# A change to a kernel

A Trainium2 kernel in Tile for eight cores. Each change is traced through the code before it is run; then its result is given, and at the end why.

## The inputs

From the reference program:

~~~python
kernel_name = 'mk_hybrid_d1_jaxref_r4_b17724'
~~~

The reference program's inputs, by name, type and shape, before any split over the cores:

~~~text
L0_attn_a_x: bfloat16 [4, 2048, 256]
L0_attn_a_Wq: bfloat16 [256, 256]
L0_attn_a_Wk: bfloat16 [256, 256]
L0_attn_a_Wv: bfloat16 [256, 256]
L0_attn_a_Wo: bfloat16 [256, 256]
L0_attn_b_Wq: bfloat16 [256, 256]
L0_attn_b_bq: bfloat16 [256]
L0_attn_b_Wk: bfloat16 [256, 256]
L0_attn_b_bk: bfloat16 [256]
L0_attn_b_Wv: bfloat16 [256, 256]
L0_attn_b_bv: bfloat16 [256]
L0_ffn_W_r: bfloat16 [256, 256]
L0_ffn_W_k: bfloat16 [256, 256]
L0_ffn_W_v: bfloat16 [256, 256]
L0_ffn_mu_r: bfloat16 [256]
L0_ffn_mu_k: bfloat16 [256]
~~~

## The kernel

This version passes the check below.

~~~python
import numpy as np
from contextlib import ExitStack
import concourse.bass as bass
import concourse.tile as tile
from concourse import mybir
from concourse.libnrt import CoreAddress
from concourse.replica_groups import get_dma_mask_from_physical, logical_to_physical_core_id
AF = mybir.ActivationFunctionType
ALU = mybir.AluOpType
AX = mybir.AxisListType
f32 = mybir.dt.float32
i32 = mybir.dt.int32
bf = mybir.dt.bfloat16
POOL = mybir.EngineType.Pool
D = 256
T = 2048
NB = 16
EPS = 1e-5
NEG = -30000.0
WARM = 176
def input_shard_spec():
    ab = ("core_a", "core_b")
    return {
        "L0_attn_a_x": (ab, None, None),
        "L0_attn_a_Wq": ("hbm", None),
        "L0_attn_a_Wk": ("hbm", None),
        "L0_attn_a_Wv": ("hbm", None),
    }
def _bf16(a):
    import ml_dtypes
    return np.asarray(a, dtype=ml_dtypes.bfloat16)
def _tables():
    pos = np.arange(T)
    rows = np.stack([np.ones(T), (pos // 8) * 8, pos % 8]).astype(np.float32)
    sel = np.zeros((8, 3, 2, 256), np.float32)
    for r in range(8):
        g = r & 1
        for i in range(8):
            slope = np.float64(2.0) ** (-8.0 * (8 * g + i + 1) / 16)
            slope = np.float64(np.float32(slope))
            parts = []
            rem = slope
            for _ in range(3):
                p = np.float64(_bf16(rem))
                parts.append(p)
                rem = rem - p
            c0 = (i // 4) * 128 + (i % 4) * 32
            for k, p in enumerate(parts):
                sel[r, 0, 0, c0 + 16 + 2 * k] = p
                sel[r, 0, 0, c0 + 17 + 2 * k] = p
                sel[r, 1, 0, c0 + 22 + 2 * k] = -1
                sel[r, 2, 0, c0 + 23 + 2 * k] = -1
                sel[r, 1, 1, c0 + 16 + 2 * k] = 1
                sel[r, 2, 1, c0 + 17 + 2 * k] = 1
                sel[r, 0, 1, c0 + 22 + 2 * k] = p
                sel[r, 0, 1, c0 + 23 + 2 * k] = p
            sel[r, 0, 1, c0 + 28] = 1
    csel = np.zeros((128, 128), np.float32)
    for j in range(4):
        csel[32 * j : 32 * j + 16, 32 * j + 28] = -0.5
    p = np.arange(128)[:, None]
    j = np.arange(128)[None]
    band = np.where(np.abs(j - p) <= 64, 0.0, NEG)
    edge = np.zeros((128, 64), np.float32)
    k = np.arange(64)[:, None]
    q = np.arange(64)[None]
    edge[:64] = np.where(q >= k, 0.0, NEG)
    edge[64:] = np.where(q <= k, 0.0, NEG)
    diag = np.where(p > j, NEG, 0.0)
    tabs = np.concatenate([np.eye(128), diag, diag.T, csel, band, edge], axis=1)
    return rows, sel, tabs
def kernel(tc, ins, outs):
    nc = tc.nc
    with ExitStack() as es:
        const = es.enter_context(tc.sbuf_pool(name="const", bufs=1))
        _build(tc, nc, ins, outs[0], es, const)
def _build(tc, nc, ins, out, es, const):
    rows, sel, tabs = _tables()
    pid = nc.sync.partition_id()
    wk = es.enter_context(tc.sbuf_pool(name="wk", bufs=2))
    pp = es.enter_context(tc.sbuf_pool(name="pp", bufs=4))
    ps_s = es.enter_context(tc.psum_pool(name="ps_s", bufs=1))
    ps_a = es.enter_context(tc.psum_pool(name="ps_a", bufs=2))
    ps_m = es.enter_context(tc.psum_pool(name="ps_m", bufs=2))
    def mm(o, l, r, start=True, stop=True, **kw):
        return nc.tensor.matmul(o, l, r, start=start, stop=stop, skip_group_check=True, **kw)
    def ctile(shape, dt, name, tag=None):
        return const.tile(shape, dt, name=name, tag=tag or name)
    def misc(shape, dt, name):
        return ps_m.tile(shape, dt, name=name, tag="misc")
    V, S, G = nc.vector, nc.scalar, nc.gpsimd
    sbig = ps_s.tile([128, 4, 2, 256], f32, name="sbig")
    pend = []
    count = [0]
    def step(emit_s, emit_pv):
        half = count[0] % 2
        count[0] += 1
        pend.append((emit_pv, emit_s(half)))
        if len(pend) > 2:
            return drain(1)
    def drain(n=None):
        last = None
        for _ in range(len(pend) if n is None else n):
            f, st = pend.pop(0)
            last = f(st)
        return last
    x_in = ins["L0_attn_a_x"]
    xr = x_in[0].rearrange("(n p) d -> p n d", p=128)
    x_tm = ctile([128, NB, D], bf, "x_tm", "tA")
    wnat = ctile([128, 3, D], bf, "wnat")
    tabt = ctile([128, tabs.shape[1]], bf, "tabt")
    tabh = nc.inline_tensor(np.ascontiguousarray(_bf16(tabs)), name="tb_tabs")
    prow = ctile([3, T], bf, "prow")
    prh = nc.inline_tensor(_bf16(rows), name="tb_prow")
    selh = nc.inline_tensor(_bf16(sel.reshape(24, 512)), name="tb_sel")
    selt = ctile([3, 2, 256], bf, "selt")
    nc.sync.dma_start(out=x_tm[:, 0:2, :], in_=xr[:, 0:2, :])
    nc.scalar.dma_start(out=x_tm[:, 2:4, :], in_=xr[:, 2:4, :])
    nc.gpsimd.dma_start(out=tabt[:], in_=tabh[:, :])
    for i, nm in enumerate(["Wq", "Wk", "Wv"]):
        [nc.sync, nc.scalar, nc.sync][i].dma_start(out=wnat[:, i, :], in_=ins["L0_attn_a_" + nm][:, :])
    nc.scalar.dma_start(out=prow[:], in_=prh[:, :])
    nc.sync.dma_start(out=selt[:].rearrange("a b c -> a (b c)"), in_=selh[bass.ds(pid * 3, 3), :])
    for i in range(1, 4):
        nc.scalar.dma_start(out=x_tm[:, 4 * i : 4 * i + 4, :], in_=xr[:, 4 * i : 4 * i + 4, :])
    ident = tabt[:, 0:128]
    mneg = tabt[:, 128:256]
    mnegT = tabt[:, 256:384]
    cselt = tabt[:, 384:512]
    maskt = tabt[:, 512:704]
    mhalf = ctile([128, 4], f32, "mhalf")
    G.memset(mhalf[:], -0.5)
    def ln_blocks(src, n, dst, tag):
        mv = wk.tile([128, 4, 2], f32, name="mv" + tag)
        st = wk.tile([128, 4, 6], f32, name="st" + tag)
        rs = wk.tile([128, 4], f32, name="rs" + tag)
        for i in range(n):
            V.bn_stats(st[:, i, :], src(i))
            V.bn_aggr(mv[:, i, :], st[:, i, :])
        ve = wk.tile([128, 4], f32, name="ve" + tag)
        G.tensor_scalar(ve[:, 0:n], mv[:, 0:n, 1], EPS, None, ALU.add)
        G.tensor_tensor(rs[:, 0:n], ve[:, 0:n], mhalf[:, 0:n], ALU.pow)
        for i in range(n):
            V.tensor_scalar(dst(i), src(i), mv[:, i, 0:1], rs[:, i : i + 1], ALU.subtract, ALU.mult)
    wTp = ctile([128, 2, 2, 256], bf, "wTp")
    wvT = ctile([128, 2, 128], bf, "wvT")
    G.memset(wTp[:], 0.0)
    for c in range(2):
        pt = misc([128, 3, 128], bf, "ptw")
        for i in range(3):
            nc.tensor.transpose(pt[:, i, :], wnat[:, i, c * 128 : (c + 1) * 128], ident)
        dq = wTp[:, c, 0, :].rearrange("p (h e) -> p h e", e=32)[:, :, 0:16]
        dk = wTp[:, c, 1, :].rearrange("p (h e) -> p h e", e=32)[:, :, 0:16]
        S.mul(dq, pt[:, 0, :].rearrange("p (h e) -> p h e", e=16), 0.25)
        S.copy(dk, pt[:, 1, :].rearrange("p (h e) -> p h e", e=16))
        S.copy(wvT[:, c, :], pt[:, 2, :])
    xnT = ctile([128, 2, T], bf, "xnT", "tX")
    QTb = ctile([128, 2, T], bf, "QTb", "tQ")
    QTa = ctile([128, 2, T], bf, "QTa")
    KTa = ctile([128, 2, T], bf, "KTa")
    Vaug = ctile([128, NB, 8, 32], bf, "Vaug")
    mpad = ctile([128, 2, 128], bf, "mpad")
    yl = [ctile([128, 2, 7, 128], bf, "yl0"), ctile([128, 2, 4, 128], bf, "yl1")]
    xl = [ctile([128, 7, D], bf, "xl0"), ctile([128, 4, D], bf, "xl1")]
    gath = ctile([128, 4, NB, D], bf, "gath")
    G.memset(mpad[:], 0.0)
    G.memset(Vaug[:, :, :, 16:32], 1.0)
    G.memset(yl[0][:], 0.0)
    G.memset(yl[1][:], 0.0)
    G.memset(gath[:], 0.0)
    cc = es.enter_context(
        tc.collective(replica_groups=[list(range(8))], shared_outs=[yl[0][:], yl[1][:], gath[:]], sems=4))
    sem_y = cc.sems[0:2]
    sem_g = cc.sems[2:4]
    def send(arm, target, dst, src, sem):
        base = arm.logical - arm.logical % 8
        ph = logical_to_physical_core_id(base + target)
        pa = CoreAddress.from_physical(ph)
        mask = get_dma_mask_from_physical(arm.pa.phys, ph)
        cc.remote_dma(dst, src, remote_sem=sem, pid=pa.pnc, routing_id=pa.rid, dma_engine_mask=mask)
    def increments(arm, sender, target):
        base = arm.logical - arm.logical % 8
        a = logical_to_physical_core_id(base + sender)
        b = logical_to_physical_core_id(base + target)
        return bin(get_dma_mask_from_physical(a, b)).count("1")
    def true_max(b, gr):
        w = 128 * (b + 1)
        bs = slice(128 * b, 128 * b + 128)
        col = mpad[:, gr, :].rearrange("p (h e) -> p h e", e=32)[:, :, 28:29]
        for k0 in range(0, w, 256):
            kw = min(256, w - k0)
            half = count[0] % 2
            count[0] += 1
            for j in range(4):
                r = slice(32 * j, 32 * j + 32)
                mm(sbig[:, j, half, 0:kw], QTb[r, gr, bs], KTa[r, gr, k0 : k0 + kw], tile_position=(32 * j, 0))
            if k0 + kw == w:
                for j in range(4):
                    mm(sbig[:, j, half, kw - 128 : kw], ident, mnegT, start=False)
            if k0 == 0:
                V.tensor_reduce(col, sbig[:, :, half, 0:kw], AX.X, ALU.max, negate=True)
            else:
                m2 = wk.tile([128, 4, 1], bf, name="m2")
                V.tensor_reduce(m2[:], sbig[:, :, half, 0:kw], AX.X, ALU.max, negate=True)
                V.tensor_tensor(col, col, m2[:], ALU.min)
        pc = misc([128, 128], f32, "pcm")
        mm(pc[:], mpad[:, gr, :], ident)
        V.tensor_tensor(QTa[:, gr, bs], pc[:], QTb[:, gr, bs], ALU.add)
    def proj(t):
        sl = slice(512 * t, 512 * t + 512)
        xn = wk.tile([128, 4, D], bf, name="xn")
        ln_blocks(lambda i: x_tm[:, 4 * t + i, :], 4, lambda i: xn[:, i, :], "a")
        for c in range(2):
            pt = misc([128, 512], bf, "ptx")
            for i in range(4):
                nc.tensor.transpose(pt[:, i * 128 : (i + 1) * 128], xn[:, i, c * 128 : (c + 1) * 128], ident)
            V.tensor_copy(xnT[:, c, sl], pt[:])
        for gr in range(2):
            gs = slice(128 * gr, 128 * gr + 128)
            pk = misc([128, 512], f32, "pk")
            for c in range(2):
                mm(pk[:], wTp[:, c, 1, gs], xnT[:, c, sl], start=c == 0, stop=False)
            mm(pk[:], selt[:, 1, gs], prow[:, sl], start=False)
            S.copy(KTa[:, gr, sl], pk[:])
            pq = misc([128, 512], f32, "pq")
            for c in range(2):
                mm(pq[:], wTp[:, c, 0, gs], xnT[:, c, sl], start=c == 0, stop=False)
            mm(pq[:], selt[:, 0, gs], prow[:, sl], start=False)
            S.copy(QTb[:, gr, sl], pq[:])
            P1 = wk.tile([128, 512], bf, name="P1")
            P2 = wk.tile([128, 512], bf, name="P2")
            V.tensor_tensor(P1[:], QTb[:, gr, sl], KTa[:, gr, sl], ALU.mult)
            V.scalar_tensor_tensor(P2[:], QTb[:, gr, sl], 4.0, QTb[:, gr, sl], ALU.mult, ALU.mult)
            pc = misc([128, 512], f32, "pc")
            mm(pc[:], cselt, P1[:], stop=False)
            mm(pc[:], cselt, P2[:], start=False)
            lo = 256 if t == 0 else 0
            V.tensor_tensor(QTa[:, gr, 512 * t + lo : 512 * t + 512], pc[:, lo:512],
                            QTb[:, gr, 512 * t + lo : 512 * t + 512], ALU.add)
            if t == 0:
                for b in range(2):
                    true_max(b, gr)
        pv = misc([128, 4, 128], f32, "pv")
        for i in range(4):
            b = 4 * t + i
            for c in range(2):
                mm(pv[:, i, :], xnT[:, c, b * 128 : (b + 1) * 128], wvT[:, c, :], start=c == 0, stop=c == 1)
        S.copy(Vaug[:, 4 * t : 4 * t + 4, :, 0:16], pv[:].rearrange("p b (h e) -> p b h e", e=16))
    atms = {}
    def attn_steps(t):
        atm = wk.tile([128, 4, 128], bf, name="atm")
        atms[t] = atm
        out_ = []
        for qt in (2 * t, 2 * t + 1):
            for gr in range(2):
                accs = []
                for kb in range(2 * qt + 2):
                    out_.append(a_step(atm, accs, qt, gr, kb))
        return out_
    def a_step(atm, accs, qt, gr, kb):
        off = max(0, kb - 2 * qt) * 128
        w = 256 - off
        q0 = qt * 256 + off
        def emit_s(half):
            if kb < 2 * qt:
                for j in range(2):
                    mm(sbig[:, j, half, 0:WARM], ident, QTa[:, 0, 0:WARM])
            for j in range(4):
                r = slice(32 * j, 32 * j + 32)
                mm(sbig[:, j, half, 0:w], KTa[r, gr, kb * 128 : (kb + 1) * 128], QTa[r, gr, q0 : q0 + w],
                   tile_position=(32 * j, 0))
            if kb >= 2 * qt:
                for j in range(4):
                    mm(sbig[:, j, half, 0:128], ident, mneg, start=False)
            P = pp.tile([128, 4, 256], bf, name="P")
            S.activation(P[:, :, 0:w], sbig[:, :, half, 0:w], AF.Exp)
            return P
        def emit_pv(P):
            if not accs:
                accs.append(ps_a.tile([128, 512], f32, name="acc"))
            acc = accs[0]
            for j in range(4):
                last = mm(acc[32 * j : 32 * j + 32, off:256], Vaug[:, kb, gr * 4 + j, :], P[:, j, 0:w],
                          start=kb == 0, stop=kb == 2 * qt + 1, tile_position=(0, 32 * j))
            if kb == 2 * qt + 1:
                ot = wk.tile([128, 256], bf, name="ot")
                V.tensor_copy(ot[:], acc[:, 0:256])
                pt = misc([128, 2, 4, 32], bf, "pto")
                for b in range(2):
                    nc.tensor.transpose(pt[:, b, :, :], ot[:, b * 128 : (b + 1) * 128], ident)
                rc = wk.tile([128, 2, 4, 1], f32, name="rc")
                V.reciprocal(rc[:], pt[:, :, :, 16:17])
                b0 = 2 * (qt % 2)
                V.tensor_tensor(
                    atm[:, b0 : b0 + 2, gr * 64 : gr * 64 + 64].rearrange("p b (h e) -> p b h e", e=16),
                    pt[:, :, :, 0:16], rc[:].to_broadcast([128, 2, 4, 16]), ALU.mult)
            return last
        return emit_s, emit_pv
    def exchange(t, wait_seg=None):
        atm = atms[t]
        for arm in tc.SwitchCoreId([POOL], n=128):
            r = arm.logical % 8
            g = r & 1
            for tg in range(2):
                for si, (f, n) in enumerate([(5 * tg, 7), (10 + 2 * tg, 4)]):
                    b0, b1 = max(4 * t, f), min(4 * t + 4, f + n)
                    if b0 < b1:
                        send(arm, r - g + tg, yl[si][:, g, b0 - f : b1 - f, :], atm[:, b0 - 4 * t : b1 - 4 * t, :],
                             sem_y[0 if t < 3 else 1])
            if wait_seg is not None:
                tot = 0
                for tt in (range(3) if wait_seg == 0 else [3]):
                    for f, n in [(5 * g, 7), (10 + 2 * g, 4)]:
                        if max(4 * tt, f) < min(4 * tt + 4, f + n):
                            tot += increments(arm, r - g, r) + increments(arm, r - g + 1, r)
                cc.wait_inc(sem_y[wait_seg], tot, acquire=[yl[0][:], yl[1][:]] if wait_seg == 0 else [yl[1][:]])
    def prep_weights():
        def load_w(name, eng):
            t = wk.tile([128, 2, D], bf, name="wld", tag="wld", bufs=4)
            eng.dma_start(out=t[:], in_=ins[name][:, :].rearrange("(a p) d -> p a d", p=128))
            return t
        def wT(t, dst_copy):
            for c in range(2):
                pt = misc([128, D], bf, "ptw2")
                for a in range(2):
                    nc.tensor.transpose(pt[:, a * 128 : (a + 1) * 128], t[:, a, c * 128 : (c + 1) * 128], ident)
                dst_copy(c, pt)
        W = {}
        mu = ctile([128, 2, 2], bf, "mu")
        for i, nm in enumerate(["mu_r", "mu_k"]):
            nc.sync.dma_start(out=mu[:, i, :], in_=ins["L0_ffn_" + nm][:].rearrange("(c p) -> p c", p=128))
        muf = ctile([128, 2, 2, 2], f32, "muf")
        V.tensor_copy(muf[:, :, :, 0], mu[:])
        V.tensor_scalar(muf[:, :, :, 1], mu[:], -1.0, 1.0, ALU.mult, ALU.add)
        for nm, sh in [("wo", [128, 2, D]), ("wr", [128, 2, 2, D]), ("wk", [128, 2, 2, D]), ("wvf", [128, 2, D]),
                       ("wb", [128, 2, 2, 512]), ("wbv", [128, 2, D]), ("brow", [1, 3, D]), ("bpad", [1, 2, 512]),
                       ("ones", [1, 128])]:
            W[nm] = ctile(sh, bf, "W" + nm)
        W["bcol"] = ctile([128, 2, 4], f32, "Wbcol")
        def scaled(dst, i):
            def f(c, pt):
                for s in range(2):
                    V.tensor_scalar(dst[:, c, s, :], pt[:], muf[:, i, c, s : s + 1], None, ALU.mult)
            return f
        wT(load_w("L0_attn_a_Wo", nc.sync), lambda c, pt: V.tensor_copy(W["wo"][:, c, :], pt[:]))
        wT(load_w("L0_ffn_W_r", nc.sync), scaled(W["wr"], 0))
        wT(load_w("L0_ffn_W_k", nc.sync), scaled(W["wk"], 1))
        wT(load_w("L0_ffn_W_v", nc.sync), lambda c, pt: V.tensor_scalar(W["wvf"][:, c, :], pt[:], 0.5, None, ALU.mult))
        G.memset(W["wb"][:], 0.0)
        for i, nm in enumerate(["L0_attn_b_Wq", "L0_attn_b_Wk"]):
            t = load_w(nm, nc.sync)
            for c in range(2):
                d = W["wb"][:, i, c, :].rearrange("p (h e) -> p h e", e=32)[:, :, 0:16]
                V.tensor_scalar(d, t[:, c, :].rearrange("p (h e) -> p h e", e=16), 0.25 if i == 0 else 1.0, None, ALU.mult)
        nc.sync.dma_start(out=W["wbv"][:], in_=ins["L0_attn_b_Wv"][:, :].rearrange("(a p) d -> p a d", p=128))
        for i, nm in enumerate(["bq", "bk", "bv"]):
            nc.sync.dma_start(out=W["brow"][:, i, :], in_=ins["L0_attn_b_" + nm][:].unsqueeze(0))
        bp = W["bpad"]
        G.memset(bp[:], 0.0)
        G.memset(W["ones"][:], 1.0)
        for i in range(2):
            V.tensor_scalar(bp[:, i, :].rearrange("p (h e) -> p h e", e=32)[:, :, 0:16],
                            W["brow"][:, i, :].rearrange("p (h e) -> p h e", e=16), 0.25 if i == 0 else 1.0, None, ALU.mult)
        G.memset(bp[:, 1, :].rearrange("p (h e) -> p h e", e=32)[:, :, 16:17], 1.0)
        pb = misc([128, 8], f32, "pb")
        for i in range(2):
            for hg in range(4):
                mm(pb[:, 4 * i + hg : 4 * i + hg + 1], bp[:, i, hg * 128 : hg * 128 + 128], W["ones"][:, 0:1])
        V.tensor_copy(W["bcol"][:].rearrange("p a b -> p (a b)"), pb[:])
        return W
    def load_xl():
        gs = pid % 2
        xf = x_in[0]
        nc.sync.dma_start(out=xl[0][:], in_=xf[bass.ds(gs * 640, 896), :].rearrange("(n p) d -> p n d", p=128))
        nc.sync.dma_start(out=xl[1][:], in_=xf[bass.ds(gs * 256 + 1280, 512), :].rearrange("(n p) d -> p n d", p=128))
    o_tm = {}
    vinit = []
    def segment(si, nb, nq, o0, W):
        x1 = ctile([128, 7, D], f32, "x1", "tA")
        n1 = ctile([128, 7, D], bf, "n1")
        nT = ctile([128, 2, 1 + 896], bf, "nT")
        kact = ctile([128, 2, 896], bf, "kact")
        x2 = ctile([128, 7, D], f32, "x2")
        Qb = ctile([128, 4, 896], bf, "Qb", "tQ")
        Kb = ctile([128, 4, 896], bf, "Kb")
        Vb = ctile([128, 7, 16, 32], bf, "Vb", "tX")
        VL = ctile([128, 7, 16, 32], bf, "VL")
        VU = ctile([128, 7, 16, 32], bf, "VU")
        otb = ctile([128, 4, 768], bf, "otb")
        ob = ctile([128, 7, D], bf, "o_tm")
        o_tm[si] = ob
        def pairs(n, f=0):
            return [(b, min(2, n - b)) for b in range(f, n, 2)]
        G.memset(nT[:, :, 0:1], 0.0)
        G.memset(Vb[:, 0:nb, :, 16:32], 1.0)
        G.memset(VL[64:128, 0:nb, :, :], 0.0)
        G.memset(VU[0:64, 0:nb, :, :], 0.0)
        def norm_T(src, b, n, tag):
            ln_blocks(lambda i: src[:, b + i, :], n, lambda i: n1[:, b + i, :], tag)
            pt = misc([128, 2, 256], bf, "ptn")
            for i in range(n):
                for c in range(2):
                    nc.tensor.transpose(pt[:, c, i * 128 : (i + 1) * 128], n1[:, b + i, c * 128 : (c + 1) * 128], ident)
            S.copy(nT[:, :, 1 + b * 128 : 1 + (b + n) * 128], pt[:, :, 0 : n * 128])
        def ffn(b, n, src, dst):
            t0 = b * 128
            w = n * 128
            pk = misc([128, 2, 256], f32, "pkf")
            for o in range(2):
                k = 0
                for c in range(2):
                    for s in range(2):
                        mm(pk[:, o, 0:w], W["wk"][:, c, s, o * 128 : (o + 1) * 128], nT[:, c, 1 + t0 - s : 1 + t0 - s + w],
                           start=k == 0, stop=k == 3)
                        k += 1
            kr = wk.tile([128, 2, 256], bf, name="kr")
            V.tensor_scalar(kr[:, :, 0:w], pk[:, :, 0:w], 0.0, None, ALU.max)
            V.tensor_tensor(kact[:, :, t0 : t0 + w], kr[:, :, 0:w], kr[:, :, 0:w], ALU.mult)
            pr = misc([128, 2, D], f32, "prf")
            for i in range(n):
                k = 0
                for c in range(2):
                    for s in range(2):
                        c0 = 1 + t0 + i * 128 - s
                        mm(pr[:, i, :], nT[:, c, c0 : c0 + 128], W["wr"][:, c, s, :], start=k == 0, stop=k == 3)
                        k += 1
            sg = wk.tile([128, 2, D], bf, name="sg")
            S.activation(sg[:, 0:n, :], pr[:, 0:n, :], AF.Tanh, scale=0.5)
            pv = misc([128, 2, D], f32, "pvf")
            for i in range(n):
                for c in range(2):
                    mm(pv[:, i, :], kact[:, c, t0 + i * 128 : t0 + (i + 1) * 128], W["wvf"][:, c, :], start=c == 0, stop=c == 1)
            u = wk.tile([128, 2, D], f32, name="uf")
            V.scalar_tensor_tensor(u[:, 0:n, :], sg[:, 0:n, :], 1.0, pv[:, 0:n, :], ALU.add, ALU.mult)
            G.tensor_tensor(dst, u[:, 0:n, :], src[:, b : b + n, :], ALU.add)
        for b, n in pairs(nb):
            pt = misc([128, 2, 256], bf, "pta")
            for i in range(n):
                for s in range(2):
                    nc.tensor.transpose(pt[:, s, i * 128 : (i + 1) * 128], yl[si][:, s, b + i, :], ident)
            aT = wk.tile([128, 2, 256], bf, name="aT")
            V.tensor_copy(aT[:, :, 0 : n * 128], pt[:, :, 0 : n * 128])
            py = misc([128, 2, D], f32, "py")
            for i in range(n):
                for s in range(2):
                    mm(py[:, i, :], aT[:, s, i * 128 : (i + 1) * 128], W["wo"][:, s, :], start=s == 0, stop=s == 1)
            V.tensor_tensor(x1[:, b : b + n, :], py[:, 0:n, :], xl[si][:, b : b + n, :], ALU.add)
            norm_T(x1, b, n, "b")
            ffn(b, n, x1, x2[:, b : b + n, :])
        for b, n in pairs(nb):
            norm_T(x2, b, n, "c")
            w = n * 128
            t0 = 1 + b * 128
            for i, dstt in enumerate([Qb, Kb]):
                for hp in range(2):
                    pq = misc([128, 2, 256], f32, "pqb")
                    for h2 in range(2):
                        hg = 2 * hp + h2
                        for c in range(2):
                            mm(pq[:, h2, 0:w], W["wb"][:, i, c, hg * 128 : (hg + 1) * 128], nT[:, c, t0 : t0 + w],
                               start=c == 0, stop=c == 1)
                    V.tensor_tensor(dstt[:, 2 * hp : 2 * hp + 2, b * 128 : b * 128 + w], pq[:, :, 0:w],
                                    W["bcol"][:, i, 2 * hp : 2 * hp + 2].unsqueeze(2).to_broadcast([128, 2, w]), ALU.add)
            pv = misc([128, 2, D], f32, "pvb")
            for i in range(n):
                for c in range(2):
                    mm(pv[:, i, :], nT[:, c, t0 + i * 128 : t0 + (i + 1) * 128], W["wbv"][:, c, :], start=c == 0, stop=False)
                mm(pv[:, i, :], W["ones"][:], W["brow"][:, 2, :], start=False)
            S.copy(Vb[:, b : b + n, :, 0:16], pv[:, 0:n, :].rearrange("p b (h e) -> p b h e", e=16))
            G.tensor_copy(VL[0:64, b : b + n, :, :], Vb[0:64, b : b + n, :, :])
            G.tensor_copy(VU[64:128, b : b + n, :, :], Vb[64:128, b : b + n, :, :])
        x3 = ctile([128, 7, D], f32, "x3", "tA")
        def c_step(accs, a0, a1, hg, lb):
            q0 = lb * 128
            def emit_s(half):
                for j in range(4):
                    mm(sbig[:, j, half, 0:192], ident, maskt)
                for j in range(4):
                    r = slice(32 * j, 32 * j + 32)
                    mm(sbig[:, j, half, 0:128], Kb[r, hg, q0 : q0 + 128], Qb[r, hg, q0 : q0 + 128],
                       start=False, tile_position=(32 * j, 0))
                for j in range(4):
                    r = slice(32 * j, 32 * j + 32)
                    if lb + 1 < nb:
                        mm(sbig[0:64, j, half, 128:192], Kb[r, hg, q0 + 128 : q0 + 192], Qb[r, hg, q0 + 64 : q0 + 128],
                           start=False, tile_position=(32 * j, 0))
                    if lb > 0:
                        mm(sbig[64:128, j, half, 128:192], Kb[r, hg, q0 - 64 : q0], Qb[r, hg, q0 : q0 + 64],
                           start=False, tile_position=(32 * j, 64))
                P = pp.tile([128, 4, 256], bf, name="P")
                S.activation(P[:, :, 0:192], sbig[:, :, half, 0:192], AF.Exp)
                return P
            def emit_pv(P):
                if not accs:
                    accs.append(ps_a.tile([128, 512], f32, name="acc"))
                acc = accs[0]
                c0 = (lb - a0) * 128
                mms = [(Vb, lb, c0, 128, 0)]
                if lb + 1 < nb:
                    mms.append((VL, lb + 1, c0 + 64, 64, 128))
                if lb > 0:
                    mms.append((VU, lb - 1, c0, 64, 128))
                for m, (vt, kb, qc, wd, pc) in enumerate(mms):
                    for j in range(4):
                        last = mm(acc[32 * j : 32 * j + 32, qc : qc + wd], vt[:, kb, hg * 4 + j, :], P[:, j, pc : pc + wd],
                                  start=lb == a0 and m == 0, tile_position=(0, 32 * j))
                if lb == a1 - 1:
                    V.tensor_copy(otb[:, hg, a0 * 128 : a1 * 128], acc[:, 0 : (a1 - a0) * 128])
                    if hg == 3:
                        for l in range(a0, a1):
                            c_out(l)
                return last
            return emit_s, emit_pv
        def c_out(lb):
            pt = misc([128, 4, 4, 32], bf, "ptc")
            for hg in range(4):
                nc.tensor.transpose(pt[:, hg, :, :], otb[:, hg, lb * 128 : (lb + 1) * 128], ident)
            rc = wk.tile([128, 4, 4, 1], f32, name="rcb")
            V.reciprocal(rc[:], pt[:, :, :, 16:17])
            y = wk.tile([128, 4, 4, 16], f32, name="yb")
            V.tensor_tensor(y[:], pt[:, :, :, 0:16], rc[:].to_broadcast([128, 4, 4, 16]), ALU.mult)
            G.tensor_tensor(x3[:, lb, :], y[:].rearrange("p a b c -> p (a b c)"), x2[:, lb, :], ALU.add)
        csteps = []
        for a0 in range(0, nq, 4):
            a1 = min(a0 + 4, nq)
            for hg in range(4):
                accs = []
                for lb in range(a0, a1):
                    csteps.append(c_step(accs, a0, a1, hg, lb))
        yield csteps
        for b, n in pairs(nq):
            norm_T(x3, b, n, "d")
            if b + n > o0:
                f = max(b, o0)
                ffn(f, b + n - f, x3, ob[:, f : b + n, :])
    def gather(si):
        for arm in tc.SwitchCoreId([POOL], n=128):
            r = arm.logical % 8
            g = r & 1
            l0, l1 = [[(0, 6), (1, 6)], [(1, 3), (1, 4)]][si][g]
            f = [5 * g, 10 + 2 * g][si]
            send(arm, 0, gath[:, r // 2, f + l0 : f + l1, :], o_tm[si][:, l0:l1, :], sem_g[si])
            if r == 0:
                cc.wait_inc(sem_g[si], sum(increments(arm, s, 0) for s in range(8)), acquire=[gath[:]])
        lo, hi = [(0, 11), (11, 16)][si]
        for b in range(4):
            [nc.sync, nc.scalar][b % 2 if si else 0].dma_start(
                out=out[b, lo * 128 : hi * 128, :].rearrange("(n p) d -> p n d", p=128), in_=gath[:, b, lo:hi, :])
    def run(steps):
        last = None
        for st in steps:
            last = step(*st) or last
        return last
    proj(0)
    for t in range(3):
        st = attn_steps(t)
        h = len(st) // 2
        run(st[:h])
        proj(t + 1)
        if t == 1:
            W = prep_weights()
            load_xl()
        run(st[h:])
        drain()
        exchange(t, wait_seg=0 if t == 2 else None)
    st = attn_steps(3)
    last = run(st[:8])
    g0 = segment(0, 7, 6, 0, W)
    with tc.issue_after(last.ins):
        cst = next(g0)
    run(st[8:30])
    rest = st[30:]
    n = len(cst)
    for i, c in enumerate(cst):
        step(*c)
        run(rest[i * len(rest) // n : (i + 1) * len(rest) // n])
    drain()
    exchange(3, wait_seg=1)
    next(g0, None)
    gather(0)
    g1 = segment(1, 4, 4, 1, W)
    run(next(g1))
    drain()
    next(g1, None)
    gather(1)
~~~

## The check

Each version is built for the chip and then run in the instruction-level simulator with its race detector on. The run must end, and the outputs must be finite and agree with the reference within bounds. A version can fail by a data race, a semaphore race, a deadlock, NaN or inf, wrong values, a read of memory that it has not written, or a refusal by the build. The simulator fills memory that was never written with NaN and refuses most reads of bytes that still belong to an earlier tile. Tile gives a tile its slot at its first write; tiles of one tag take their slots in the order in which the code first writes them, while other ready work may be reordered; a deadlock over slots is found when the kernel is built.

## Change 1, to the kernel above

~~~diff
--- before.py
+++ after.py
@@ -17,7 +17,7 @@
 NB = 16
 EPS = 1e-5
 NEG = -30000.0
-WARM = 176
+WARM = 352
 def input_shard_spec():
     ab = ("core_a", "core_b")
     return {
@@ -79,8 +79,7 @@
     pid = nc.sync.partition_id()
     wk = es.enter_context(tc.sbuf_pool(name="wk", bufs=2))
     pp = es.enter_context(tc.sbuf_pool(name="pp", bufs=4))
-    ps_s = es.enter_context(tc.psum_pool(name="ps_s", bufs=1))
-    ps_a = es.enter_context(tc.psum_pool(name="ps_a", bufs=2))
+    ps_s = es.enter_context(tc.psum_pool(name="ps_s", bufs=3))
     ps_m = es.enter_context(tc.psum_pool(name="ps_m", bufs=2))
     def mm(o, l, r, start=True, stop=True, **kw):
         return nc.tensor.matmul(o, l, r, start=start, stop=stop, skip_group_check=True, **kw)
@@ -89,15 +88,20 @@
     def misc(shape, dt, name):
         return ps_m.tile(shape, dt, name=name, tag="misc")
     V, S, G = nc.vector, nc.scalar, nc.gpsimd
-    sbig = ps_s.tile([128, 4, 2, 256], f32, name="sbig")
     pend = []
-    count = [0]
+    nxt = []
+    def s_tile():
+        return ps_s.tile([128, 2, 512], f32, name="s")
     def step(emit_s, emit_pv):
-        half = count[0] % 2
-        count[0] += 1
-        pend.append((emit_pv, emit_s(half)))
-        if len(pend) > 2:
+        first = nxt.pop() if nxt else s_tile()
+        pend.append((emit_pv, emit_s(first, s_tile())))
+        if len(pend) > 1:
             return drain(1)
+    def warm():
+        t = s_tile()
+        for jj in range(2):
+            mm(t[:, jj, 0:WARM], ident, wsrc[:, 0:WARM])
+        nxt.append(t)
     def drain(n=None):
         last = None
         for _ in range(len(pend) if n is None else n):
@@ -128,6 +132,8 @@
     mnegT = tabt[:, 256:384]
     cselt = tabt[:, 384:512]
     maskt = tabt[:, 512:704]
+    wsrc = ctile([128, 512], bf, "wsrc")
+    G.memset(wsrc[:], 0.0)
     mhalf = ctile([128, 4], f32, "mhalf")
     G.memset(mhalf[:], -0.5)
     def ln_blocks(src, n, dst, tag):
@@ -187,22 +193,23 @@
         w = 128 * (b + 1)
         bs = slice(128 * b, 128 * b + 128)
         col = mpad[:, gr, :].rearrange("p (h e) -> p h e", e=32)[:, :, 28:29]
-        for k0 in range(0, w, 256):
-            kw = min(256, w - k0)
-            half = count[0] % 2
-            count[0] += 1
+        for k0 in range(0, w, 512):
+            kw = min(512, w - k0)
+            ts = [s_tile(), s_tile()]
             for j in range(4):
                 r = slice(32 * j, 32 * j + 32)
-                mm(sbig[:, j, half, 0:kw], QTb[r, gr, bs], KTa[r, gr, k0 : k0 + kw], tile_position=(32 * j, 0))
-            if k0 + kw == w:
-                for j in range(4):
-                    mm(sbig[:, j, half, kw - 128 : kw], ident, mnegT, start=False)
-            if k0 == 0:
-                V.tensor_reduce(col, sbig[:, :, half, 0:kw], AX.X, ALU.max, negate=True)
-            else:
-                m2 = wk.tile([128, 4, 1], bf, name="m2")
-                V.tensor_reduce(m2[:], sbig[:, :, half, 0:kw], AX.X, ALU.max, negate=True)
-                V.tensor_tensor(col, col, m2[:], ALU.min)
+                mm(ts[j // 2][:, j % 2, 0:kw], QTb[r, gr, bs], KTa[r, gr, k0 : k0 + kw], tile_position=(32 * j, 0))
+            for pr in range(2):
+                if k0 + kw == w:
+                    for jj in range(2):
+                        mm(ts[pr][:, jj, kw - 128 : kw], ident, mnegT, start=False)
+                cp = col[:, 2 * pr : 2 * pr + 2, :]
+                if k0 == 0:
+                    V.tensor_reduce(cp, ts[pr][:, :, 0:kw], AX.X, ALU.max, negate=True)
+                else:
+                    m2 = wk.tile([128, 2, 1], bf, name="m2")
+                    V.tensor_reduce(m2[:], ts[pr][:, :, 0:kw], AX.X, ALU.max, negate=True)
+                    V.tensor_tensor(cp, cp, m2[:], ALU.min)
         pc = misc([128, 128], f32, "pcm")
         mm(pc[:], mpad[:, gr, :], ident)
         V.tensor_tensor(QTa[:, gr, bs], pc[:], QTb[:, gr, bs], ALU.add)
@@ -251,49 +258,49 @@
         atm = wk.tile([128, 4, 128], bf, name="atm")
         atms[t] = atm
         out_ = []
-        for qt in (2 * t, 2 * t + 1):
-            for gr in range(2):
-                accs = []
-                for kb in range(2 * qt + 2):
-                    out_.append(a_step(atm, accs, qt, gr, kb))
+        for gr in range(2):
+            accs = []
+            for kb in range(4 * t + 4):
+                out_.append(a_step(atm, accs, t, gr, kb))
         return out_
     def a_step(atm, accs, qt, gr, kb):
-        off = max(0, kb - 2 * qt) * 128
-        w = 256 - off
-        q0 = qt * 256 + off
-        def emit_s(half):
-            if kb < 2 * qt:
-                for j in range(2):
-                    mm(sbig[:, j, half, 0:WARM], ident, QTa[:, 0, 0:WARM])
+        off = max(0, kb - 4 * qt) * 128
+        w = 512 - off
+        q0 = qt * 512 + off
+        def emit_s(*ts):
             for j in range(4):
                 r = slice(32 * j, 32 * j + 32)
-                mm(sbig[:, j, half, 0:w], KTa[r, gr, kb * 128 : (kb + 1) * 128], QTa[r, gr, q0 : q0 + w],
-                   tile_position=(32 * j, 0))
-            if kb >= 2 * qt:
+                m = mm(ts[j // 2][:, j % 2, 0:w], KTa[r, gr, kb * 128 : (kb + 1) * 128], QTa[r, gr, q0 : q0 + w],
+                       tile_position=(32 * j, 0))
+            if kb >= 4 * qt:
                 for j in range(4):
-                    mm(sbig[:, j, half, 0:128], ident, mneg, start=False)
-            P = pp.tile([128, 4, 256], bf, name="P")
-            S.activation(P[:, :, 0:w], sbig[:, :, half, 0:w], AF.Exp)
-            return P
-        def emit_pv(P):
+                    mm(ts[j // 2][:, j % 2, 0:128], ident, mneg, start=False)
+            Ps = []
+            for pr in range(2):
+                P = pp.tile([128, 2, 512], bf, name="P")
+                S.activation(P[:, :, 0:w], ts[pr][:, :, 0:w], AF.Exp)
+                Ps.append(P)
+            return Ps
+        def emit_pv(Ps):
             if not accs:
-                accs.append(ps_a.tile([128, 512], f32, name="acc"))
+                accs.append(ps_m.tile([128, 512], f32, name="acc", tag="misc"))
             acc = accs[0]
             for j in range(4):
-                last = mm(acc[32 * j : 32 * j + 32, off:256], Vaug[:, kb, gr * 4 + j, :], P[:, j, 0:w],
-                          start=kb == 0, stop=kb == 2 * qt + 1, tile_position=(0, 32 * j))
-            if kb == 2 * qt + 1:
-                ot = wk.tile([128, 256], bf, name="ot")
-                V.tensor_copy(ot[:], acc[:, 0:256])
-                pt = misc([128, 2, 4, 32], bf, "pto")
-                for b in range(2):
+                last = mm(acc[32 * j : 32 * j + 32, off:512], Vaug[:, kb, gr * 4 + j, :], Ps[j // 2][:, j % 2, 0:w],
+                          start=kb == 0, stop=kb == 4 * qt + 3, tile_position=(0, 32 * j))
+            if kb == 4 * qt + 3:
+                ot = wk.tile([128, 512], bf, name="ot")
+                V.tensor_copy(ot[:], acc[:])
+                pt = misc([128, 4, 4, 32], bf, "pto")
+                for b in range(4):
                     nc.tensor.transpose(pt[:, b, :, :], ot[:, b * 128 : (b + 1) * 128], ident)
-                rc = wk.tile([128, 2, 4, 1], f32, name="rc")
+                rc = wk.tile([128, 4, 4, 1], f32, name="rc")
                 V.reciprocal(rc[:], pt[:, :, :, 16:17])
-                b0 = 2 * (qt % 2)
                 V.tensor_tensor(
-                    atm[:, b0 : b0 + 2, gr * 64 : gr * 64 + 64].rearrange("p b (h e) -> p b h e", e=16),
-                    pt[:, :, :, 0:16], rc[:].to_broadcast([128, 2, 4, 16]), ALU.mult)
+                    atm[:, :, gr * 64 : gr * 64 + 64].rearrange("p b (h e) -> p b h e", e=16),
+                    pt[:, :, :, 0:16], rc[:].to_broadcast([128, 4, 4, 16]), ALU.mult)
+            elif kb < 4 * qt:
+                warm()
             return last
         return emit_s, emit_pv
     def exchange(t, wait_seg=None):
@@ -470,41 +477,54 @@
             G.tensor_copy(VL[0:64, b : b + n, :, :], Vb[0:64, b : b + n, :, :])
             G.tensor_copy(VU[64:128, b : b + n, :, :], Vb[64:128, b : b + n, :, :])
         x3 = ctile([128, 7, D], f32, "x3", "tA")
-        def c_step(accs, a0, a1, hg, lb):
-            q0 = lb * 128
-            def emit_s(half):
+        def c_step(accs, a0, a1, hg, b, n):
+            w = n * 192
+            def emit_s(*ts):
                 for j in range(4):
-                    mm(sbig[:, j, half, 0:192], ident, maskt)
-                for j in range(4):
-                    r = slice(32 * j, 32 * j + 32)
-                    mm(sbig[:, j, half, 0:128], Kb[r, hg, q0 : q0 + 128], Qb[r, hg, q0 : q0 + 128],
-                       start=False, tile_position=(32 * j, 0))
-                for j in range(4):
-                    r = slice(32 * j, 32 * j + 32)
+                    mm(ts[j // 2][:, j % 2, 0:w].rearrange("p (i c) -> p i c", c=192), ident,
+                       maskt.unsqueeze(1).to_broadcast([128, n, 192]))
+                for lb in range(b, b + n):
+                    q0 = lb * 128
+                    c0 = 192 * (lb - b)
+                    for j in range(4):
+                        r = slice(32 * j, 32 * j + 32)
+                        mm(ts[j // 2][:, j % 2, c0 : c0 + 128], Kb[r, hg, q0 : q0 + 128], Qb[r, hg, q0 : q0 + 128],
+                           start=False, tile_position=(32 * j, 0))
+                for lb in range(b, b + n):
+                    q0 = lb * 128
+                    c0 = 192 * (lb - b) + 128
+                    for j in range(4):
+                        r = slice(32 * j, 32 * j + 32)
+                        if lb + 1 < nb:
+                            mm(ts[j // 2][0:64, j % 2, c0 : c0 + 64], Kb[r, hg, q0 + 128 : q0 + 192],
+                               Qb[r, hg, q0 + 64 : q0 + 128], start=False, tile_position=(32 * j, 0))
+                        if lb > 0:
+                            mm(ts[j // 2][64:128, j % 2, c0 : c0 + 64], Kb[r, hg, q0 - 64 : q0],
+                               Qb[r, hg, q0 : q0 + 64], start=False, tile_position=(32 * j, 64))
+                Ps = []
+                for pr in range(2):
+                    P = pp.tile([128, 2, 512], bf, name="P")
+                    S.activation(P[:, :, 0:w], ts[pr][:, :, 0:w], AF.Exp)
+                    Ps.append(P)
+                return Ps
+            def emit_pv(Ps):
+                if not accs:
+                    accs.append(ps_m.tile([128, 512], f32, name="acc", tag="misc"))
+                acc = accs[0]
+                for lb in range(b, b + n):
+                    qc = (lb - a0) * 128
+                    pc = 192 * (lb - b)
+                    mms = [(Vb, lb, qc, 128, pc)]
                     if lb + 1 < nb:
-                        mm(sbig[0:64, j, half, 128:192], Kb[r, hg, q0 + 128 : q0 + 192], Qb[r, hg, q0 + 64 : q0 + 128],
-                           start=False, tile_position=(32 * j, 0))
+                        mms.append((VL, lb + 1, qc + 64, 64, pc + 128))
                     if lb > 0:
-                        mm(sbig[64:128, j, half, 128:192], Kb[r, hg, q0 - 64 : q0], Qb[r, hg, q0 : q0 + 64],
-                           start=False, tile_position=(32 * j, 64))
-                P = pp.tile([128, 4, 256], bf, name="P")
-                S.activation(P[:, :, 0:192], sbig[:, :, half, 0:192], AF.Exp)
-                return P
-            def emit_pv(P):
-                if not accs:
-                    accs.append(ps_a.tile([128, 512], f32, name="acc"))
-                acc = accs[0]
-                c0 = (lb - a0) * 128
-                mms = [(Vb, lb, c0, 128, 0)]
-                if lb + 1 < nb:
-                    mms.append((VL, lb + 1, c0 + 64, 64, 128))
-                if lb > 0:
-                    mms.append((VU, lb - 1, c0, 64, 128))
-                for m, (vt, kb, qc, wd, pc) in enumerate(mms):
-                    for j in range(4):
-                        last = mm(acc[32 * j : 32 * j + 32, qc : qc + wd], vt[:, kb, hg * 4 + j, :], P[:, j, pc : pc + wd],
-                                  start=lb == a0 and m == 0, tile_position=(0, 32 * j))
-                if lb == a1 - 1:
+                        mms.append((VU, lb - 1, qc, 64, pc + 128))
+                    for m, (vt, kb, qs, wd, ps) in enumerate(mms):
+                        for j in range(4):
+                            last = mm(acc[32 * j : 32 * j + 32, qs : qs + wd], vt[:, kb, hg * 4 + j, :],
+                                      Ps[j // 2][:, j % 2, ps : ps + wd],
+                                      start=lb == a0 and m == 0, tile_position=(0, 32 * j))
+                if b + n == a1:
                     V.tensor_copy(otb[:, hg, a0 * 128 : a1 * 128], acc[:, 0 : (a1 - a0) * 128])
                     if hg == 3:
                         for l in range(a0, a1):
@@ -525,8 +545,8 @@
             a1 = min(a0 + 4, nq)
             for hg in range(4):
                 accs = []
-                for lb in range(a0, a1):
-                    csteps.append(c_step(accs, a0, a1, hg, lb))
+                for b in range(a0, a1, 2):
+                    csteps.append(c_step(accs, a0, a1, hg, b, min(2, a1 - b)))
         yield csteps
         for b, n in pairs(nq):
             norm_T(x3, b, n, "d")
@@ -564,22 +584,20 @@
         drain()
         exchange(t, wait_seg=0 if t == 2 else None)
     st = attn_steps(3)
-    last = run(st[:8])
+    last = run(st[:6])
     g0 = segment(0, 7, 6, 0, W)
     with tc.issue_after(last.ins):
-        cst = next(g0)
-    run(st[8:30])
-    rest = st[30:]
-    n = len(cst)
-    for i, c in enumerate(cst):
-        step(*c)
-        run(rest[i * len(rest) // n : (i + 1) * len(rest) // n])
+        c0 = next(g0)
+    run(st[6:])
     drain()
     exchange(3, wait_seg=1)
+    run(c0)
+    last = drain()
+    g1 = segment(1, 4, 4, 1, W)
+    c1 = next(g1)
+    run(c1)
+    drain()
     next(g0, None)
     gather(0)
-    g1 = segment(1, 4, 4, 1, W)
-    run(next(g1))
-    drain()
     next(g1, None)
     gather(1)
~~~

### Trace

1. The diff, in order.
 - `WARM` goes from 176 to 352.
 - Pool `ps_a` goes. `ps_s` becomes three slots of `[128, 2, 512]` f32. `sbig` and `count` go.
 - `nxt`, `s_tile` and `warm` are new. `step` now keeps one pending step instead of two.
 - `wsrc` `[128, 512]` bf16 is new in `const`.
 - `true_max` uses two s tiles and chunks of 512.
 - `attn_steps`/`a_step` use 512 queries per step, two `P` tiles, and `acc` in tag `misc`.
 - `c_step` takes two blocks per step, with a broadcast mask.
 - The tail reorders `g0`, `g1`, exchange and gather.

2. PSUM space. An s tile is 2*512*4 = 4096 B, so 2 banks, and three slots take 6. `ps_m` has two one-bank slots. The total is 8 of 8 banks, which fits.

3. SBUF space, in bytes per partition.
 - `const` before the weights: 105376, including `wsrc` 1024 and `gath` 32768.
 - Weights with `mu` and `muf`: 15200.
 - Segment tiles outside the shared tags: 49184.
 - `wk`: 2 * 13216 = 26432, with `ot` now 1024, plus `wld` 4096.
 - `pp`: 4 * 2048 = 8192.
 
 The sum is 208480 against about 208 KiB. It fits with about 4.3 KiB left.

4. `warm` and `nxt`. Is an s tile ever left over or read unwritten? `warm()` runs only under `elif kb < 4 * qt`, at most once per drained step, and the next `step` pops its tile. The last warm of a group comes from kb = 4*qt-1, drained in the step for kb = 4*qt, and is consumed by the step for kb = 4*qt+1. For t = 0 it never runs. `wsrc` is written by `G.memset(wsrc[:], 0.0)` before any use, and 352 columns are 1408 B, inside one bank. The following score matmul has `start=True` and replaces the zeros. A warm tile held across `proj(t + 1)` takes one of three s slots, and `proj` for t > 0 uses none. This closes.

5. Row tiles and banks. `ts[j // 2][:, j % 2, 0:w]` gives each j its own bank, since a `[512]` f32 row is exactly 2 KiB. The Trainium skill's PSUM page warns against two row tiles writing one bank at once; four banks for four row tiles meets that.

6. `a_step` by hand, t = 1: kb runs 0..7. For kb = 0, off = 0, w = 512, q0 = 512. For kb = 5, off = 128, w = 384, q0 = 640 = kb*128, so `mneg` on columns 0:128 lies on the diagonal. For kb = 7, w = 128. `acc` starts at kb = 0 over 0:512 of quadrant j, and later writes to `off:512` add. The two `P` tiles are written over 0:w and read over 0:w. `atm` receives all four blocks. The values hold.

7. `P` slots: four. Step k writes two while step k-1 still holds two; `drain(1)` in step k emits the readers of k-1. Step k+1 can therefore obtain slots.

8. `acc` in tag `misc`, two slots. During `proj(t + 1)` one slot is held by an open `acc`. Does any helper need two misc tiles at once? In `proj` each of `ptx`, `pk`, `pq`, `pc`, `pv` is consumed before the next is first written. `prep_weights`, `norm_T` and `ffn` behave likewise. At the end of a group, `V.tensor_copy(ot[:], acc[:])` is the last read of `acc`, before `pto`. One remaining slot is enough.

9. `true_max`: w is 128 or 256, so there is a single pass. `col` has shape `[128, 4, 1]`, and `col[:, 2 * pr : 2 * pr + 2, :]` matches a reduction of `[128, 2, kw]`. Sound.

10. `c_step`: n is always 2 (blocks 0,2 / 4 for nq = 6; 0,2 for nq = 4), w = 384. The mask matmul with `start=True` writes all 128 partitions of columns 0:384 in each of four banks, from a step-0 moving operand over SBUF. The later matmuls add inside it. In `emit_pv`, pc is 0 or 192, matching c0. At lb = 0 the unscored half holds finite mask values and meets zero rows of `VL`. The values hold.

11. The tail. The old order was `next(g0, None)`, `gather(0)`, then `segment(1, ...)`. The new order is `c1 = next(g1)`, `run(c1)`, `drain()`, then `next(g0, None)`. What does the resumed `g0` still read? After `yield csteps` it runs `norm_T(x3, b, n, "d")` and `ffn(f, b + n - f, x3, ...)`. So segment 0's `x3`, `n1`, `nT` and `kact` stay live until then.

12. Where do those live? `x3 = ctile([128, 7, D], f32, "x3", "tA")` and `x1 = ctile([128, 7, D], f32, "x1", "tA")` share tag `tA` in `const`, which has `bufs=1`. Segment 1's `x1` is first written by `V.tensor_tensor(x1[:, b : b + n, :], py...)` inside `next(g1)`. It needs the one slot that segment 0's `x3` holds. A slot is released only after all accessors of its tile, and the last ones are in the resumed `g0`. `nT` is in the same position: segment 1's `G.memset(nT[:, :, 0:1], 0.0)` waits for segment 0's second half.

13. Could the scheduler run the resumed `g0` ahead of `g1`'s first part and so free `x3`? Ready work may be reordered, but the resumed `g0` writes misc tiles: `ptn` in `norm_T`, then `pkf`, `prf`, `pvf` in `ffn`. Tiles of one tag are first written in code order, so these come after segment 1's misc tiles, its first `ptn` included. That `ptn` transposes segment 1's `n1`, which comes from segment 1's `x1`.

14. The cycle:
 - segment 1's `x1` waits for the release of segment 0's `x3`;
 - that release waits for segment 0's final `ffn`, which reads `src` = `x3` after its own misc tiles;
 - those misc tiles wait behind segment 1's `ptn`;
 - segment 1's `ptn` waits for segment 1's `x1`.
 
 Nothing in it depends on timing. In the old order segment 0's second half preceded every segment 1 write, so the cycle did not exist.

15. Remaining places. `last = run(st[:6])` returns a matmul from the drained steps, so `last.ins` exists. `exchange(3, wait_seg=1)` still precedes segment 1's reads of `yl[1]`, and semaphore totals are unchanged. Both `gather` calls follow their `ob` writes in code.

16. Forecast: space, indices, banks and values hold. The reordered tail keeps segment 0's `x3` and `nT` live over segment 1's first writes to the same single-slot tags, and the misc order closes the loop. That is certain on every schedule and should be met as a slot deadlock while the kernel is built.

Verdict before the run: it deadlocks (chance of passing: 3 in 100).

### Result

The version deadlocked.

~~~text
concourse.bass_interp.DeadlockException: Deadlock detected!
Tile nT_4409 (needed by I-4419, InstMemset from kernel.py::401) is waiting for a slot of tag 'nT' (without tag= or offset=, a tile's tag is its name) of pool 'const' (bufs=1); all of that tag's slots are held by nT_2376.
Tile s_4683 (needed by I-4686, InstMatmult from kernel.py::85) is waiting for a slot of tag 's' (without tag= or offset=, a tile's tag is its name) of pool 'ps_s' (bufs=3); all of that tag's slots are held by s_4652, s_4653, s_4682.
Tile x1_4407 (needed by I-4435, InstTensorTensor from kernel.py::454) is waiting for a slot of tag 'tA' of pool 'const' (bufs=1); all of that tag's slots are held by x3_2823.
If the tiles on a line above must be live at the same time, raise bufs= for their tag or give some of them another tag.
Core 0, ins I-4439, InstBNStats from kernel.py::144 deadlocked waiting for instruction I-4435, InstTensorTensor from kernel.py::454 to complete in instruction I-4439
Core 0, ins I-4440, InstBNStatsAggregate from kernel.py::145 deadlocked waiting for instruction I-4439, InstBNStats from kernel.py::144 to complete in instruction I-4440
Core 0, ins I-4441, InstBNStats from kernel.py::144 deadlocked waiting for instruction I-4435, InstTensorTensor from kernel.py::454 to complete in instruction I-4441
Core 0, ins I-4442, InstBNStatsAggregate from kernel.py::145 deadlocked waiting for instruction I-4441, InstBNStats from kernel.py::144 to complete in instruction I-4442
Core 0, ins I-4444, InstTensorScalarPtr from kernel.py::147 deadlocked waiting for instruction I-4440, InstBNStatsAggregate from kernel.py::145 to complete in instruction I-4444
Core 0, ins I-4444, InstTensorScalarPtr from kernel.py::147 deadlocked waiting for instruction I-4442, InstBNStatsAggregate from kernel.py::145 to complete in instruction I-4444
[cut]
~~~

## Trying a fix

Steps 11 to 14 found it: `x1_4407` and `nT_4409` belong to segment 1, `x3_2823` and `nT_2376` to segment 0, whose resumed half comes too late. The `s_4683` line likely follows from it. About 4.3 KiB left cannot double `x3`, so the order must yield.

~~~diff
--- before.py
+++ after.py
@@ -594,10 +594,10 @@
     run(c0)
     last = drain()
+    next(g0, None)
+    gather(0)
     g1 = segment(1, 4, 4, 1, W)
     c1 = next(g1)
     run(c1)
     drain()
-    next(g0, None)
-    gather(0)
     next(g1, None)
     gather(1)
~~~

Segment 0's last uses of `x3` and `nT`, with their misc tiles, now precede segment 1's first writes, so the cycle opens. No tile or byte is added. `gather(0)` still follows `ob`'s writes and precedes segment 1's. The remaining risk is a fault that the deadlock hid, such as wrong values in the paired `c_step` or a race; the recount of blocks and columns shows none. Chance of passing: 90 in 100.

The patched version passed the check.

The pass confirms that the order of the tail was the fault and that space, banks and values hold; the patched version was not run on a chip. The patch cures the fault, but gives up that part of the change which put segment 1's scores before segment 0's second half. "so the order must yield" is too strong: `QTa` and `KTa`, 8192 B each, are dead after the last attention steps, and their tags could hold segment tiles.

## Why change 1 failed

The deciding rule is that a tag with `bufs=1` has one slot, released only after every access to its tile, and that tiles of one tag are first written in code order. The second half comes from the check's text, the slot count from `const`. Before the change, `next(g0, None)` stood ahead of `g1 = segment(1, 4, 4, 1, W)`, so segment 0's last readers came first.

On a chip. The build stops while the instructions are being ordered, so no program exists and nothing reaches a chip.

The trace in hindsight. The forecast was right. Steps 11 to 14 decided it: two slot conflicts in `const`, and the `misc` order that closes the loop.

In step 4 the walk of the warm tile is right: `step` pops `nxt` and calls `emit_s` before `drain(1)`, so the step for kb = 4*qt drains kb = 4*qt-1 and leaves its warm tile to the step for kb = 4*qt+1. Its sentence on a warm tile held across `proj(t + 1)` is false, without effect on the forecast: `run(st[:h])` ends with the step for kb = 4*t+3, which drains kb = 4*t+2, so `nxt` is empty there. A warm tile is held after `run(st[:6])`, over `next(g0)`, and that part takes no s tile.

Step 3 is slightly high. The printed shapes, padded to 32 B, give 13184 B for `wk`; 13216 is reached only with `m2`, which the single pass of step 9 never allocates. The sum is thus 64 B too large, and the fit stands.

The patched version settles the open doubts on space, banks, `acc` in `misc`, the warm tiles and the two-block mask, since it keeps them all and passes. The exact sum in step 3 is not shown by any run.

To carry over. When a change moves the resumed half of a generator behind another generator's start, list the tags all of whose slots are still held by tiles that the resumed half accesses, and check whether the second generator first writes new tiles of those tags. The kernel deadlocks if something also keeps the resumed half behind those writes, as the write order of the shared tag `misc` does here.
